# A change to a kernel

A Trainium2 kernel in raw Bass. Each change is traced through the code before it is run; then its result is given, and at the end why.

## The inputs

The reference program's inputs, by name, type and shape:

~~~text
x: float32 [2, 1024, 256]
ctx_768: float32 [2, 77, 192]
L0_attn_W_in: float32 [2064, 256]
L0_attn_b_in: float32 [2064]
L0_attn_in_ln_w: float32 [256]
L0_attn_in_ln_b: float32 [256]
L0_attn_W_out: float32 [256, 512]
L0_attn_out_ln_w: float32 [256]
L0_attn_out_ln_b: float32 [256]
L0_attn_smear_factor: float32 [16]
L0_attn_log_scale: float32 [16]
L0_xattn_Wq: float32 [256, 1024]
L0_xattn_Wk: float32 [192, 1024]
L0_xattn_Wv: float32 [192, 1024]
L0_xattn_Wout: float32 [1024, 256]
L0_xattn_bout: float32 [256]
L0_ffn_gate_w: bfloat16 [32, 256]
L0_ffn_bias: float32 [32]
L0_ffn_W1: bfloat16 [32, 256, 128]
L0_ffn_W3: bfloat16 [32, 256, 128]
L0_ffn_W2: bfloat16 [32, 128, 256]
L0_ffn_sw1: bfloat16 [128, 256]
L0_ffn_sw3: bfloat16 [128, 256]
L0_ffn_sw2: bfloat16 [256, 128]
L1_attn_Wq: float32 [256, 1024]
L1_attn_Wk: float32 [256, 256]
L1_attn_Wv: float32 [256, 256]
L1_attn_Wo: float32 [1024, 256]
L1_xattn_Wq: float32 [256, 256]
L1_xattn_bq: float32 [256]
L1_xattn_Wkv: float32 [512, 192]
L1_xattn_bkv: float32 [512]
L1_xattn_Wo: float32 [256, 256]
L1_xattn_bo: float32 [256]
L1_ffn_Ws1: float32 [256, 128]
L1_ffn_Ws2: float32 [128, 256]
L1_ffn_W1: float32 [8, 256, 128]
L1_ffn_W2: float32 [8, 128, 256]
L1_ffn_Wr: float32 [256, 8]
L2_attn_Wq: float32 [256, 256]
L2_attn_Wk: float32 [256, 256]
L2_attn_Wv: float32 [256, 256]
L2_attn_Wo: float32 [256, 256]
L2_xattn_Wq: float32 [256, 256]
L2_xattn_Wk: float32 [256, 192]
L2_xattn_Wv: float32 [256, 192]
L2_xattn_Wo: float32 [256, 256]
L2_xattn_bo: float32 [256]
L2_ffn_prototypes: float32 [32, 256]
L2_ffn_B: float32 [32, 16, 256]
L2_ffn_A: float32 [32, 256, 16]
L2_ffn_bias: float32 [32, 256]
L2_ffn_temp: float32 []
L3_attn_W_dq: float32 [128, 256]
L3_attn_W_uq: float32 [256, 128]
L3_attn_W_dkv: float32 [128, 256]
L3_attn_W_uk: float32 [256, 128]
L3_attn_W_uv: float32 [256, 128]
L3_attn_W_o: float32 [256, 256]
L3_xattn_g_x: float32 [256]
L3_xattn_b_x: float32 [256]
L3_xattn_g_c: float32 [192]
L3_xattn_b_c: float32 [192]
L3_xattn_Wq: float32 [256, 1024]
L3_xattn_Wk: float32 [192, 1024]
L3_xattn_Wv: float32 [192, 1024]
L3_xattn_Wo: float32 [1024, 256]
L3_ffn_ln_scale: float32 [256]
L3_ffn_ln_bias: float32 [256]
L3_ffn_attn_w: float32 [256, 256]
L3_ffn_attn_b: float32 [256]
L3_ffn_gate_w: float32 [8, 256]
L3_ffn_w1: float32 [8, 256, 1024]
L3_ffn_b1: float32 [8, 1024]
L3_ffn_w2: float32 [8, 1024, 256]
L3_ffn_b2: float32 [8, 256]
L3_ffn_next_w: float32 [256, 256]
L3_ffn_next_b: float32 [256]
~~~

## The kernel

This version passes the check below. Parts that the changes do not touch are left out, as marked.

~~~python
from contextlib import ExitStack, contextmanager
import concourse.bass as bass
from concourse import mybir
F32 = mybir.dt.float32
BF16 = mybir.dt.bfloat16
ALU = mybir.AluOpType
ACT = mybir.ActivationFunctionType
AX = mybir.AxisListType
P = 128
D = 256
DC = D // P
B, T = 2, 1024
N = B * T
NT = N // P
TB = T // P
# ... lines 16 to 21 left out
ds = bass.ds
# ... lines 23 to 30 left out
    def __init__(self, eng, sem, n, turn):
        self.eng, self.sem, self.n, self.turn, self.at = eng, sem, n, turn, 0
# ... lines 33 to 36 left out
    def value(self, at=None):
        return self.turn * self.n + (self.at if at is None else at)
    def wait(self, at=None):
# ... lines 40 to 43 left out
    def __init__(self, k, name):
        self.k, self.name, self.ctx, self.sems, self.s = k, name, ExitStack(), [], {}
    def sb(self, name, shape, dt=F32):
        return self.ctx.enter_context(self.k.nc.sbuf_tensor(f"{self.name}_{name}", shape, dt))
    def sem(self, name):
        s = self.k.nc.alloc_semaphore(f"{self.name}_{name}")
        self.sems.append(s)
        return s
    def sems_of(self, names):
        self.s.update({n: self.sem(n) for n in names.split()})
# ... lines 54 to 60 left out
def weight_rows(w, kc=None):
    return w.rearrange("(c p) n -> p c n", p=P)
class Tail:
    def __init__(self, ph, x_in, x_out, xt_out, bias=None, pre=None):
        self.ph, self.x_in, self.x_out, self.xt_out, self.bias, self.pre = ph, x_in, x_out, xt_out, bias, pre
# ... lines 66 to 81 left out
    def load(self, sp, g):
        ph = self.ph
        sp.wait_ge(ph.s["r_done"], g)
        sp.dma_start(self.xin[:], self.x_in[ds(g * GN, GN), :].rearrange("(t p) d -> p t d", p=P)).then_inc(ph.s["xin_ld"], 16)
    def store(self, pool, g):
        ph = self.ph
# ... lines 88 to 96 left out
    def _norm(self, dve, ch, g, n, src, dst, done=None):
        ph = self.ph
# ... lines 99 to 119 left out
        ph = self.ph
# ... lines 121 to 142 left out
        ph = self.ph
# ... lines 144 to 151 left out
        ph = self.ph
# ... lines 153 to 174 left out
            def _(sp):
                sp.dma_start(wb[:, 0, :], w_col).then_inc(ph.s["wb_ld"], 16)
                sp.dma_start(wb[:, 1, :], b_col).then_inc(ph.s["wb_ld"], 16)
                with sp.Fori(0, NG) as g:
                    sp.wait_ge(ph.s["xc_ready"], g)
                    sp.dma_start(xin[:, 0, :, :], x_in[ds(g * GN, GN), :].rearrange("(t p) d -> p t d", p=P)).then_inc(ph.s["xin_ld"], 16)
# ... lines 181 to 215 left out
            def _(pe):
                with pe.Fori(0, NG) as g:
                    pe.wait_ge(ph.s["xc_ready"], g + 1)
                    pe.wait_ge(ph.s["xts_ready"], g)
                    for c in range(DC):
                        for t in range(GT):
                            ins = pe.transpose(tp[:, c, t * P:(t + 1) * P], xc[:, t, c * P:(c + 1) * P], k.ident[:])
                    ins.then_inc(ph.s["turned"], 1)
            @block.gpsimd
            def _(pool):
                with pool.Fori(0, NG) as g:
                    pool.wait_ge(ph.s["xts_ready"], g + 1)
                    pool.dma_start(xnt_out[:, ds(g * GN, GN)].rearrange("(c p) t -> p c t", p=P), xts[:]).then_inc(ph.s["xt_st"], 16)
                pool.wait_ge(ph.s["xt_st"], 16 * NG)
class Unit:
    def __init__(self, tiles, scores, mask_at, maxima, exps, turns, values, group, first, last):
        self.tiles, self.scores, self.mask_at, self.maxima, self.exps = tiles, scores, mask_at, maxima, exps
        self.turns, self.values, self.group, self.first, self.last = turns, values, group, first, last
# ... lines 234 to 252 left out
        scores = [(j * step, n_blocks * M, t, kb[0] * M) for j, t in enumerate(tiles)]
        turns = [[(j * step + n * M, M, n * 512 + j * P) for j in range(GT)] for n in range(n_blocks)]
        values = [[(n * 512 + j * P, kb[n]) for n in range(n_blocks)] for j in range(GT)]
        exps = [(j, j * step, j * step + n_blocks * M) for j in range(GT)]
# ... lines 257 to 260 left out
def attention(k, name, units, heads, dk, dh, qt, kt, v_all, o_all, kv_of=1, n_keys=N, key_rows=P):
    nc = k.nc
    cross = units[0].mask_at is None
    HB = min(2, heads)
# ... lines 265 to 270 left out
    before = [sum(len(u.turns) for u in units[:i]) for i in range(U + 1)]
    G = before[-1]
    OG = units[-1].group + 1
    per = units[0].per
    with Phase(k, name) as ph:
        nslot = HB if small else 1
        qs = ph.sb("q", [kd, nslot, kc, N])
        ks = ph.sb("k", [kd, nslot, kc, n_keys])
        vs = ph.sb("v", [key_rows, HB, nblk, dh]) if small else None
        probs = ph.sb("probs", [P, 2, 1024])
        pt = ph.sb("pt", [P, 2, 1024])
        nmax = ph.sb("nmax", [P, 2, GT])
# ... lines 283 to 286 left out
        v_ready = [ph.sem(f"v_ready{p}") for p in range(HB)]
        S = [k.ps[:, 0:2, :].rearrange("p b c -> p (b c)"), k.ps[:, 2:4, :].rearrange("p b c -> p (b c)")]
        TP = [k.ps[:, 4, :], k.ps[:, 5, :]]
        O = [k.ps[:, 6, :], k.ps[:, 7, :]]
        steps = [(p, u) for p in range(HB) for u in range(U)]
        W = HB * U
        def groups_before(n):
            return (n // U) * G + before[n % U]
        with nc.Block() as block:
# ... lines 296 to 317 left out
                        pool.sem_inc(ph.s["passed"], 1)
# ... lines 319 to 321 left out
                pe.sem_inc(ph.s["values"], W)
# ... lines 323 to 376 left out
                act.sem_inc(ph.s["exps"], 2)
# ... lines 378 to 391 left out
            def _(dve):
                dve.sem_inc(ph.s["moved"], 2)
                dve.sem_inc(ph.s["normed"], 2)
                with times(dve, turns) as t:
                    base = t * W
                    def maximum(n):
# ... lines 398 to 400 left out
                        if cross:
                            w = u.maxima[0][1]
                            src = S[n % 2][:, 0:GT * u.step].rearrange("p (j c) -> p j c", j=GT)[:, :, 0:w]
# ... lines 404 to 407 left out
                    def move(n):
# ... lines 409 to 412 left out
                        for a, group in enumerate(u.turns):
                            dve.wait_ge(ph.s["turned"], t * (HB * G) + g0 + a + 1)
                            rows = group[0][1]
                            lo, w = group[0][2], len(group) * P
                            dve.tensor_copy(pt[0:rows, n % 2, lo:lo + w], TP[(g0 + a) % 2][0:rows, 0:w]).then_inc(ph.s["moved"], 1)
                    def norm(n):
# ... lines 419 to 428 left out
                        src = O[og % 2][:, 0:per * dh].rearrange("p (t d) -> p t d", d=dh)
                        h = t * HB + p
                        dst = o_all[:, tile0:tile0 + per, ds(h * dh, dh)]
                        dve.tensor_tensor(dst, src, rsum[:, og % 2, :, None].to_broadcast([P, per, dh]), ALU.mult).then_inc(ph.s["normed"], 1)
                    maximum(0)
                    for n in range(W):
                        if n + 1 < W:
                            maximum(n + 1)
                        move(n)
# ... lines 438 to 443 stand in the diff
    with Phase(k, name) as ph:
        tail_bias = ph.sb("bias", [P, D]) if bias is not None else None
        own = [ph.sb("ln_w", [P, D]), ph.sb("ln_b", [P, D])] if pre else None
        tail = Tail(ph, x_in, x_out, xt_out, tail_bias, own)
        w = ph.sb("w", [P, FC, D]) if wo is not None else None
# ... lines 449 to 451 left out
        n_ld = 16 * ((wo is not None) + (bias is not None) + 2 * bool(pre))
        TP = [k.ps[:, 0, :], k.ps[:, 1, :]]
        with nc.Block() as block:
# ... lines 455 to 466 left out
            def _(pool):
                with pool.Fori(0, NG) as g:
                    pool.wait_ge(ph.s["o_turned"] if wo is not None else ph.s["r_done"], g * FC if wo is not None else g)
                    src = o_all[:, ds(g * GT, GT), :]
# ... lines 471 to 508 left out
            def _(dve):
                if n_ld:
                    dve.wait_ge(ph.s["w_ld"], n_ld)
                with dve.Fori(0, NG) as g:
                    tail.vector(dve, g)
def l0_self_attention(k, x_in, x_out, xt_out):
    nc, a = k.nc, k.a
    H, E = 16, 512
    DH = E // H
    EC = E // P
    HPC = P // DH
    DK = DH + 2
    norm_columns(k, "l0n", x_in, k.xnt, a["L0_attn_in_ln_w"], a["L0_attn_in_ln_b"])
    qt, kt = k.dram("l0_qt", [H, DK, N]), k.dram("l0_kt", [H, DK, N])
    with ExitStack() as keep:
        v_all = keep.enter_context(nc.sbuf_tensor("l0_v_all", [P, NT, E], F32))
        o_all = keep.enter_context(nc.sbuf_tensor("l0_o_all", [P, NT, E], F32))
# ... lines 526 to 534 left out
            xs = ph.sb("xs", [P, DC, T])
            st = ph.sb("st", [P, 2, T])
# ... lines 537 to 667 left out
                            dve.tensor_tensor(v_all[:, ds(b * TB + j, 1), :], PV[:, None, :], brow[:, None, 0:E], ALU.add).then_inc(ph.s["v_ready"], 1)
# ... lines 669 to 674 left out
class Job:
    def __init__(self, parts, kind, scale=1.0, bias=None, dsts=None, n_dst=0, dst=None, needs=0):
        self.parts, self.kind, self.scale, self.bias, self.dsts, self.n_dst, self.dst, self.needs = \
            parts, kind, scale, bias, dsts, n_dst, dst, needs
def column_parts(w, xs, c):
    return [(h * 512, 512, [(w[:, d, c * P:(c + 1) * P], xs[:, d, h * 512:(h + 1) * 512]) for d in range(w.shape[1])])
            for h in range(T // 512)]
# ... lines 682 to 688 stand in the diff
    st = ph.sb("st", [P, 2, T])
# ... lines 690 to 696 stand in the diff
    firsts = [j for j in range(NJ) if jobs[j].kind == "first"]
    rows = [j for j in range(NJ) if jobs[j].kind == "rows"]
    R = len(firsts)
    out_of = [[sum(jobs[i].n_dst for i in range(j) if i % 2 == s and jobs[i].kind == "store") for j in range(NJ + 1)] for s in range(2)]
    with nc.Block() as block:
        @block.sync
        def _(sp):
            for dst, src in loads:
                sp.dma_start(dst, src).then_inc(ph.s["w_ld"], 16)
            with sp.Fori(0, B) as b:
# ... lines 707 to 720 stand in the diff
            if R:
                sp.wait_ge(ph.s["rstored"], 16 * B * R * 2 * jobs[firsts[0]].n_dst)
        @block.tensor
        def _(pe):
            pe.wait_ge(ph.s["w_ld"], 16 * len(loads))
            with pe.Fori(0, B) as b:
                pe.wait_ge(ph.s["x_ld"], 16 * b + 16)
                for j, job in enumerate(jobs):
# ... lines 729 to 734 left out
                    ins.then_inc(ph.s["jobs_done"], 1)
        @block.scalar
        def _(act):
            act.wait_ge(ph.s["w_ld"], 16 * len(loads))
# ... lines 739 to 749 stand in the diff
                        act.activation(job.dst, slot[j % 2], ACT.Identity, scale=job.scale, bias=bias).then_inc(ph.s["kept"], 1)
                        act.wait_ge(ph.s["kept"], b * len(keeps) + keeps.index(j) + 1)
                    else:
                        F = job.parts[0][1]
                        act.activation(job.dst(b), slot[j % 2].rearrange("p (t f) -> p t f", f=F), ACT.Copy).then_inc(ph.s["rows_done"], 1)
                        act.wait_ge(ph.s["rows_done"], b * len(rows) + rows.index(j) + 1)
# ... lines 756 to 762 stand in the diff
            with dve.Fori(0, B) as b:
                for n, j in enumerate(firsts):
                    for half, (f, o) in enumerate(((cos, sin), (sin, cos))):
                        dve.wait_ge(ph.s["jobs_done"], b * NJ + j + half + 1)
                        if half == 0:
                            dve.wait_ge(ph.s["rotated"], 2 * (b * R + n))
                        dve.tensor_tensor(tmp[:, 2 * half, :], slot[half], f[:], ALU.mult).then_inc(ph.s["mults"], 1)
# ... lines 770 to 775 stand in the diff
                return
# ... lines 777 to 787 stand in the diff
    nc, a = k.nc, k.a
# ... lines 789 to 795 stand in the diff
        with Phase(k, "l1p") as ph:
            w = ph.sb("w", [P, DC, FQ + 2 * FK])
# ... lines 798 to 815 stand in the diff
    qt, kt = k.dram("l2_qt", [1, D, N]), k.dram("l2_kt", [1, D, N])
    with ExitStack() as keep:
        v_all = keep.enter_context(nc.sbuf_tensor("l2_v_all", [P, NT, D], F32))
        o_all = keep.enter_context(nc.sbuf_tensor("l2_o_all", [P, NT, D], F32))
        with Phase(k, "l2p") as ph:
            w = ph.sb("w", [P, DC, 3 * D])
            xs = ph.sb("xs", [P, DC, T])
            jobs = [Job(column_parts(w, xs, c), "store", scale=D ** -0.5 if c < DC else 1.0, dsts=to_flat((qt, kt)[c // DC], c % DC), n_dst=1)
                    for c in range(2 * DC)]
            jobs += [Job(row_parts(w, xs, 2 * D, D, j), "rows", dst=lambda b, j=j: v_all[:, ds(b * TB + j, 4), :]) for j in range(0, TB, 4)]
            project_in(k, ph, k.xt, xs, jobs, [(w[:, :, i * D:(i + 1) * D], weight_rows(a[f"L2_attn_{m}"])) for i, m in enumerate(("Wq", "Wk", "Wv"))])
        attention(k, "l2a", causal_units(D), 1, D, D, qt, kt, v_all, o_all)
        project_out(k, "l2o", o_all, D, a["L2_attn_Wo"], x_in, x_out, xt_out)
# ... lines 829 to 835 stand in the diff
        k_eff = keep.enter_context(nc.sbuf_tensor("l3_k_eff", [P, 1, D], F32))
        v_eff = keep.enter_context(nc.sbuf_tensor("l3_v_eff", [P, 1, D], F32))
        with Phase(k, "l3e") as ph:
            ph.sems_of("w_ld prod copied")
            uq, uk, uv = (ph.sb(n, [P, DC, P]) for n in ("uq", "uk", "uv"))
# ... lines 841 to 843 left out
            with nc.Block() as block:
                @block.sync
                def _(sp):
                    for dst, src in ((uq, "W_uq"), (uk, "W_uk"), (uv, "W_uv"), (wo, "W_o")):
                        sp.dma_start(dst[:], weight_rows(a[f"L3_attn_{src}"])).then_inc(ph.s["w_ld"], 16)
                    sp.dma_start(dq[:], a["L3_attn_W_dq"]).then_inc(ph.s["w_ld"], 16)
# ... lines 850 to 861 left out
                def _(act):
                    for n, (dst, src) in enumerate(((inner[:], k.ps[:, 0, 0:P]), (v_eff[:, 0, :], k.ps[:, 1, 0:D]), (k_eff[:, 0, :], k.ps[:, 2, 0:D]))):
                        act.wait_ge(ph.s["prod"], n + 1)
                        act.activation(dst, src, ACT.Copy).then_inc(ph.s["copied"], 1)
                    act.wait_ge(ph.s["copied"], 3)
        with Phase(k, "l3p") as ph:
            w = ph.sb("w", [P, DC, 2 * P])
            uq = ph.sb("uq", [P, 1, D])
            xs = ph.sb("xs", [P, DC, T])
# ... lines 871 to 882 stand in the diff
    FC = F // P
    CR = CTX - P
    NM = B * M
    W = min(F, 512)
    with Phase(k, name) as ph:
# ... lines 888 to 892 left out
        st = ph.sb("st", [P, FC, NM])
        loads = [(wka[:], wk[0:P, :]), (wkb[:], wk[P:CTX, :]), (wva[:], wv[0:P, :]), (wvb[:], wv[P:CTX, :])]
# ... lines 895 to 898 left out
        else:
            rows = ph.sb("rows", [M, B, CTX])
# ... lines 901 to 910 left out
            def _(sp):
                for dst, src in loads:
                    sp.dma_start(dst, src).then_inc(ph.s["ld"], 16)
                sp.wait_ge(ph.s["k_moved"], FC)
                sp.dma_start(flat(kt).rearrange("(c p) n -> p c n", p=P), st[:]).then_inc(ph.s["k_st"], 16)
                sp.wait_ge(ph.s["k_st"], 16)
# ... lines 917 to 982 left out
def cross_attention(k, name, H, DH, x_in, x_out, xt_out, xq, wq, wk, wv, wo, scale, bq=None, bk=None, bv=None, bo=None,
                    norm=None, shared_keys=False):
    nc = k.nc
    F = H * DH
    FC = F // P
    qt, kt = k.dram(f"{name}_qt", [H, DH, N]), k.dram(f"{name}_kt", [H, DH, B * M])
    with ExitStack() as keep:
        v_all = keep.enter_context(nc.sbuf_tensor(f"{name}_v_all", [M, B, F], F32))
        o_all = keep.enter_context(nc.sbuf_tensor(f"{name}_o_all", [P, NT, F], F32))
# ... lines 992 to 994 left out
            xs = ph.sb("xs", [P, DC, T])
# ... lines 996 to 1001 left out
                    def _(sp):
                        sp.dma_start(b_q[:], bq).then_inc(ph.s["b_ld"], 16)
                    @block.vector
                    def _(dve):
                        dve.wait_ge(ph.s["b_ld"], 16)
                        dve.tensor_scalar(b_s[:], b_q[:], scale, None, ALU.mult).then_inc(ph.s["b_scaled"], 1)
                        dve.wait_ge(ph.s["b_scaled"], 1)
# ... lines 1009 to 1015 left out
    H, DH = 8, 128
# ... lines 1017 to 1059 left out
        xt_all = ph.sb("xt", [P, DC, N])
        wgb, wg = ph.sb("wgb", [P, DC, E], BF16), ph.sb("wg", [P, DC, E])
        bias = ph.sb("bias", [P, E])
        before = ph.sb("before", [P, P])
        ones = ph.sb("ones", [P, P])
        sc, sel, mask = ph.sb("sc", [P, NT, E]), ph.sb("sel", [P, NT, E]), ph.sb("mask", [P, NT, E])
        by_expert, resets, upto = ph.sb("by_expert", [P, E, NT]), ph.sb("resets", [P, E, NT]), ph.sb("upto", [P, E, NT])
        earlier = ph.sb("earlier", [P, NT, E])
# ... lines 1068 to 1075 left out
            def _(sp):
                sp.dma_start(wgb[:], weight_rows(a["L0_ffn_gate_w"])).then_inc(ph.s["ld"], 16)
                sp.dma_start(bias[:], a["L0_ffn_bias"]).then_inc(ph.s["ld"], 16)
                sp.dma_start(before[:], a["c_before"]).then_inc(ph.s["ld"], 16)
                sp.dma_start(xt_all[:], weight_rows(k.xt)).then_inc(ph.s["ld"], 16)
# ... lines 1081 to 1089 left out
                pool.tensor_copy(wg[:], wgb[:]).then_inc(ph.s["conv"], 1)
# ... lines 1091 to 1103 left out
            def _(act):
                act.wait_ge(ph.s["logits_done"], 1)
                act.activation(sc[:], logits, ACT.Sigmoid).then_inc(ph.s["sc_ready"], 1)
# ... lines 1107 to 1137 left out
        xt_all = ph.sb("xt", [P, DC, N])
# ... lines 1139 to 1148 left out
            def _(sp):
                sp.dma_start(wg[:], weight_rows(a["L1_ffn_Wr"])).then_inc(ph.s["ld"], 16)
                sp.dma_start(xt_all[:], weight_rows(k.xt)).then_inc(ph.s["ld"], 16)
            @block.gpsimd
            def _(pool):
                pool.memset(tmp[4][:], 1.0).then_inc(ph.s["conv"], 1)
                pool.wait_ge(ph.s["conv"], 1)
                pool.memset(tmp[4][:, :, 0:1], 0.0).then_inc(ph.s["conv"], 1)
            @block.tensor
            def _(pe):
                pe.wait_ge(ph.s["ld"], 32)
                for t in range(NT):
                    for d in range(DC):
                        ins = pe.matmul(logits[:, t, :], xt_all[:, d, t * P:(t + 1) * P], wg[:, d, :], start=d == 0, stop=d == DC - 1)
                ins.then_inc(ph.s["logits_done"], 1)
            @block.scalar
            def _(act):
                act.wait_ge(ph.s["gap_ready"], 1)
                act.activation(ex[:], gap[:], ACT.Exp).then_inc(ph.s["ex_ready"], 1)
# ... lines 1168 to 1195 left out
def experts(k, name, E, acc, gates, w1, w2, w3=None, half=False):
    nc = k.nc
    I = P
    gated = w3 is not None
    mats = [m for m in (w1, w3) if m is not None]
    NM = len(mats)
    with Phase(k, name) as ph:
        xt_all = ph.sb("xt", [P, DC, N])
# ... lines 1204 to 1208 left out
        w_ld = [ph.sem("w_ld0"), ph.sem("w_ld1")]
# ... lines 1210 to 1212 left out
        first = wh if half else wf
# ... lines 1214 to 1222 left out
        with nc.Block() as block:
# ... lines 1224 to 1246 left out
                        pool.sem_inc(ph.s["passed"], 1)
# ... lines 1248 to 1285 left out
            def _(dve):
# ... lines 1287 to 1289 left out
                for e, n in turns(dve):
                    W = NG * n
# ... lines 1292 to 1336 left out
        xt_all = ph.sb("xt", [P, DC, N])
# ... lines 1338 to 1345 left out
        mask = ph.sb("mask", [P, NT, E])
# ... lines 1347 to 1354 left out
            def _(sp):
                sp.dma_start(pt[:], weight_rows(a["L2_ffn_prototypes"])).then_inc(ph.s["ld"], 16)
                sp.dma_start(temp[:, 0:1], a["L2_ffn_temp"]).then_inc(ph.s["ld"], 16)
                sp.dma_start(xt_all[:], weight_rows(k.xt)).then_inc(ph.s["ld"], 16)
                sp.dma_start(xr[:], k.x_now.rearrange("(t p) d -> p t d", p=P)).then_inc(ph.s["xr_ld"], 16)
            @block.gpsimd
            def _(pool):
                pool.memset(ones[:], 1.0).then_inc(ph.s["conv"], 1)
                pool.memset(tmp[4][:], 1.0).then_inc(ph.s["conv"], 1)
                pool.wait_ge(ph.s["conv"], 2)
                pool.memset(tmp[4][:, :, 0:1], 0.0).then_inc(ph.s["conv"], 1)
# ... lines 1366 to 1432 left out
def l2_feed_forward(k, x_in, x_out, xt_out):
    nc, a = k.nc, k.a
    E, R = 32, 16
    ER = E * R
    RC = ER // P
# ... lines 1438 to 1444 left out
            xs = ph.sb("xs", [P, DC, GN])
            low = ph.sb("low", [P, 2, ER])
# ... lines 1447 to 1452 left out
                def _(sp):
                    for dst, src in ((wb[:], weight_rows(a["L2_ffn_B"])), (wa[:], weight_rows(a["L2_ffn_A"])), (bias[:], a["L2_ffn_bias"])):
                        sp.dma_start(dst, src).then_inc(ph.s["w_ld"], 16)
                    with sp.Fori(0, NG) as g:
                        sp.wait_ge(ph.s["low_done"], GT * g)
                        sp.dma_start(xs[:], k.xt[:, ds(g * GN, GN)].rearrange("(c p) t -> p c t", p=P)).then_inc(ph.s["xs_ld"], 16)
                        tail.load(sp, g)
                @block.gpsimd
                def _(pool):
                    with pool.Fori(0, NG) as g:
                        pool.wait_ge(ph.s["y_ready"], g)
                        pool.tensor_copy(wrow[:], wts[:, ds(g * GT, GT), :]).then_inc(ph.s["wrow_ready"], 1)
                        tail.store(pool, g)
                    tail.finish(pool)
# ... lines 1467 to 1471 left out
                        def lower(j):
                            pe.wait_ge(ph.s["weighted"], GT * g + max(j - 1, 0))
                            for d in range(DC):
                                ins = pe.matmul(k.ps[:, j % 2, :], xs[:, d, j * P:(j + 1) * P], wb[:, d, :], start=d == 0, stop=d == DC - 1)
                            ins.then_inc(ph.s["low_done"], 1)
# ... lines 1477 to 1516 left out
def l3_feed_forward(k, x_in, x_out, xt_out):
# ... lines 1518 to 1520 left out
    TW = 2 * P
    norm_columns(k, "f3n", x_in, k.xnt, a["L3_ffn_ln_scale"], a["L3_ffn_ln_bias"])
    with ExitStack() as keep:
        y_all = keep.enter_context(nc.sbuf_tensor("f3_y_all", [P, NT, D], F32))
        with Phase(k, "f3") as ph:
# ... lines 1526 to 1537 left out
            with nc.Block() as block:
# ... lines 1539 to 1602 left out
                def _(dve):
                    dve.wait_ge(ph.s["c_ld"], 64)
                    with dve.Fori(0, E // 2) as t:
                        for s in range(2):
# ... lines 1607 to 1619 left out
                            dve.tensor_tensor(pre[:], k.ps[:, 6, :].rearrange("p (j d) -> p j d", d=D), bnx[:, None, :].to_broadcast([P, 2, D]), ALU.add).then_inc(ph.s["pre_ready"], 1)
        project_out(k, "f3o", y_all, D, None, x_in, x_out, xt_out)
class Kernel:
    def __init__(self, nc, a):
        self.nc, self.a = nc, a
        self.ps = nc.alloc_psum_tensor("ps", [P, 8, 512], F32)
# ... lines 1626 to 1631 stand in the diff
    def dram(self, name, shape, dt=F32):
        return self.nc.dram_tensor(name, tuple(shape), dt).ap()
def constants(k):
    nc = k.nc
    with Phase(k, "const") as ph:
        ph.sems_of("ld conv")
        idf = ph.sb("idf", [P, 2, P])
        with nc.Block() as block:
            @block.sync
# ... lines 1641 to 1653 stand in the diff
    k = Kernel(nc, a)
    constants(k)
    x = a["x"]
    for n, stage in enumerate(stages):
        last = n == len(stages) - 1
# ... lines 1659 to 1661 left out
def layouts(i):
# ... lines 1663 to 1665 left out
    def rows(v, n=P):
# ... lines 1667 to 1669 left out
    def kv(w, n):
        return w.reshape((16, 2, 16) + w.shape[1:])[:, n].reshape((256,) + w.shape[1:])
    freq = np.float32(1.0) / np.float32(10000.0) ** (np.arange(0, 64, 2, dtype=np.float32) / np.float32(64))
    angle = np.tile(freq, 4)[:, None] * np.arange(T, dtype=np.float32)[None, :]
    rope = [(f(angle.astype(np.float64)) * 64 ** -0.25).astype(np.float32) for f in (np.cos, np.sin)]
    c = {k: np.asarray(v) for k, v in i.items()}
# ... lines 1676 to 1681 stand in the diff
        "L0_attn_W_in": c["L0_attn_W_in"].T,
        "L0_attn_b_col": cols(c["L0_attn_b_in"][:1024]),
        "L0_attn_b_y": c["L0_attn_b_in"][2048:].reshape(16, 1),
        "L0_attn_b_row": rows(c["L0_attn_b_in"][1024:2048]),
# ... lines 1686 to 1761 left out
~~~

## The check

Each version is built for the chip and then run in the instruction-level simulator with its race detector on. The run must end, and the outputs must be finite and agree with the reference within bounds. A version can fail by a data race, a semaphore race, a deadlock, NaN or inf, wrong values, a read of memory that it has not written, or a refusal by the build. The simulator fills memory that was never written with NaN and refuses most reads of bytes that still belong to an earlier tile.

## Change 1, to the kernel above

~~~diff
--- before.py
+++ after.py
@@ -438,6 +438,207 @@
                         if n:
                             norm(n - 1)
                     norm(W - 1)
+F16 = mybir.dt.float16
+class Stack:
+    def __init__(self, dh, q_parts, k_parts, rows, max_rows, m0, m_row, m_chunk, q_fill=1.0):
+        self.dh, self.q_parts, self.k_parts, self.rows, self.max_rows = dh, q_parts, k_parts, rows, max_rows
+        self.m0, self.m_row, self.m_chunk, self.q_fill = m0, m_row, m_chunk, q_fill
+STACK_32 = Stack(32, [(0, 0, "h"), (0, 32, "h"), (0, 64, "l")], [(0, 0, "h"), (0, 32, "l"), (0, 64, "h")], [104], 102, 96, 102, 0)
+STACK_16 = Stack(16, [(0, 0, "h"), (0, 16, "h"), (0, 32, "l"), (0, 48, "l")], [(0, 0, "h"), (0, 16, "l"), (0, 32, "h"), (0, 48, "l")],
+                 [68], 66, 64, 66, 0, q_fill=0.0)
+STACK_64 = Stack(64, [(0, 0, "h"), (0, 64, "h"), (1, 0, "l")], [(0, 0, "h"), (0, 64, "l"), (1, 0, "h")], [128, 66], 128, 64, 64, 1)
+HU = 4
+QC = 512
+def causal_attention(k, name, H, stack, q, kk, v_all, o_all, kv_of=1, q_pos=None, k_pos=None):
+    nc = k.nc
+    dh = stack.dh
+    V1 = dh + 1
+    C = len(stack.rows)
+    R = stack.m_row
+    NA = NT + 1
+    GQ = QC // P
+    blocks = [(b, c, j) for b in range(B) for c in range(T // QC) for j in range((c + 1) * GQ)]
+    NB = len(blocks)
+    OG = B * T // QC
+    group_of = [b * (T // QC) + c for b, c, j in blocks]
+    last_of = [max(n for n in range(NB) if group_of[n] == g) for g in range(OG)]
+    n_ld = len(stack.q_parts) + len(stack.k_parts) + (2 if q_pos is not None else 0)
+    assert NB % 4 == 0 and (HU * NA) % 2 == 0 and H % HU == 0 and H > HU and kv_of in (1, HU)
+    order, a = [], 0
+    for n in range(NB):
+        order.append(("second", n))
+        while a < NA and a * (NB - 4) < (n + 1) * NA:
+            order.append(("first", a))
+            a += 1
+    with Phase(k, name) as ph:
+        qs = ph.sb("qs", [P, HU, C, N], F16)
+        ks = ph.sb("ks", [P, HU, C, N], F16)
+        vs = ph.sb("vs", [P, 2, NT, V1])
+        probs = ph.sb("probs", [P, 4, QC])
+        nmax = ph.sb("nmax", [P, 2, NT])
+        mh, ml = ph.sb("mh", [NT, 2, P], F16), ph.sb("ml", [NT, 2, P], F16)
+        rinv = ph.sb("rinv", [P, 2, GQ])
+        ph.sems_of("filled a_done maxed split b_done exps values o_moved v_ready passed loading recips")
+        qk_ld = [ph.sem(f"qk_ld{p}") for p in range(HU)]
+        m_ld = [ph.sem(f"m_ld{p}") for p in range(HU)]
+        SA = [k.ps[:, 2 * i:2 * i + 2, :].rearrange("p b c -> p (b c)") for i in range(2)]
+        SB = [k.ps[:, 4, :], k.ps[:, 5, :]]
+        O = [k.ps[:, 6 + i, 0:GQ * V1].rearrange("p (t d) -> p t d", d=V1) for i in range(2)]
+        s = ph.s
+        def heads(eng):
+            with eng.Fori(0, H // HU - 1) as t:
+                for p in range(HU):
+                    yield t, p, True, True
+            for p in range(HU):
+                yield H // HU - 1, p, p < HU - 1, p < HU - 2
+        with nc.Block() as block:
+            @block.sync
+            def _(sp):
+                def load(h, t, p):
+                    sp.wait_ge(s["values"], NB * h + NB)
+                    sp.sem_inc(s["loading"], 1)
+                    kv = h if kv_of == 1 else t
+                    for dst, parts, src, head in ((qs, stack.q_parts, q, h), (ks, stack.k_parts, kk, kv)):
+                        for c, r0, part in parts:
+                            of_heads = src[part].rearrange("(h d) n -> h d n", d=dh)
+                            sp.dma_start(dst[r0:r0 + dh, p, c, :], of_heads[ds(head, 1)].rearrange("h d n -> (h d) n")).then_inc(qk_ld[p], 16)
+                    if q_pos is not None:
+                        sp.dma_start(qs[99:102, p, 0, :], q_pos[ds(h, 1)].rearrange("h r n -> (h r) n")).then_inc(qk_ld[p], 16)
+                        sp.dma_start(ks[96:99, p, 0, :], k_pos[ds(h, 1)].rearrange("h r n -> (h r) n")).then_inc(qk_ld[p], 16)
+                def maximum_rows(h, p):
+                    sp.wait_ge(s["maxed"], NA * h + NA + 2)
+                    for i, m in enumerate((mh, ml)):
+                        sp.dma_start(qs[R + i:R + i + 1, p, stack.m_chunk, :], m[:, p % 2, :]).then_inc(m_ld[p], 16)
+                sp.wait_ge(s["filled"], 2 * HU)
+                load(0, 0, 0)
+                load(1, 0, 1)
+                maximum_rows(0, 0)
+                for t, p, more, more2 in heads(sp):
+                    h = t * HU + p
+                    if more2:
+                        load(h + 2, t + (p + 2) // HU, (p + 2) % HU)
+                    if more:
+                        maximum_rows(h + 1, (p + 1) % HU)
+            @block.gpsimd
+            def _(pool):
+                for p in range(HU):
+                    pool.memset(qs[stack.m0:R + 2, p, stack.m_chunk, :], stack.q_fill).then_inc(s["filled"], 1)
+                    pool.memset(ks[stack.m0:R + 2, p, stack.m_chunk, :], 1.0).then_inc(s["filled"], 1)
+                pool.wait_ge(s["filled"], 2 * HU)
+                pool.memset(vs[:], 1.0).then_inc(s["filled"], 1)
+                pool.wait_ge(s["filled"], 2 * HU + 1)
+                def head_values(h, t, p):
+                    kv = h if kv_of == 1 else t
+                    pool.wait_ge(s["values"], NB * h + 3 * NB)
+                    pool.sem_inc(s["passed"], 1)
+                    pool.tensor_copy(vs[:, p % 2, :, 0:dh], v_all[:, :, ds(kv * dh, dh)]).then_inc(s["v_ready"], 1)
+                head_values(0, 0, 0)
+                head_values(1, 0, 1)
+                for t, p, more, more2 in heads(pool):
+                    if more2:
+                        head_values(t * HU + p + 2, t + (p + 2) // HU, (p + 2) % HU)
+            @block.tensor
+            def _(pe):
+                def first(h, t, p, i):
+                    sa = SA[(p * NA + i) % 2]
+                    if i == 0:
+                        pe.wait_ge(qk_ld[p], 16 * n_ld * t + 16 * n_ld)
+                    if i < NT:
+                        pe.wait_ge(s["maxed"], NA * h + i + 1)
+                        b, j = i // TB, i % TB
+                        w = (j + 1) * P
+                        for c0 in range(0, w, 512):
+                            cw = min(512, w - c0)
+                            pe.matmul(sa[:, c0:c0 + cw], qs[0:stack.max_rows, p, 0, i * P:(i + 1) * P],
+                                      ks[0:stack.max_rows, p, 0, b * T + c0:b * T + c0 + cw], start=True, stop=c0 + cw < w)
+                        ins = pe.matmul(sa[:, j * P:w], k.ident_b[:], k.mask[:], start=False, stop=True)
+                    else:
+                        pe.wait_ge(s["maxed"], NA * h + NT + 2)
+                        ins = pe.transpose(sa[0:NT, 0:P], nmax[:, p % 2, :], k.ident[:])
+                    ins.then_inc(s["a_done"], 1)
+                def scores(h, t, p, n):
+                    b, c, j = blocks[n]
+                    if n == 0:
+                        pe.wait_ge(m_ld[p], 32 * t + 32)
+                    pe.wait_ge(s["exps"], NB * h + n + 1)
+                    off = max(0, j * P - c * QC)
+                    w = QC - off
+                    q0, k0 = b * T + c * QC + off, b * T + j * P
+                    diagonal = j * P >= c * QC
+                    for d, r in enumerate(stack.rows):
+                        ins = pe.matmul(SB[n % 2][:, 0:w], ks[0:r, p, d, k0:k0 + P], qs[0:r, p, d, q0:q0 + w], start=d == 0,
+                                        stop=d == C - 1 and not diagonal)
+                    if diagonal:
+                        ins = pe.matmul(SB[n % 2][:, 0:P], k.ident_b[:], k.mask_t[:], start=False, stop=True)
+                    ins.then_inc(s["b_done"], 1)
+                def values(h, p, n):
+                    b, c, j = blocks[n]
+                    g = group_of[n]
+                    if n == 0:
+                        pe.wait_ge(s["v_ready"], h + 1)
+                    pe.wait_ge(s["exps"], NB * h + n + 3)
+                    if j == 0:
+                        pe.wait_ge(s["o_moved"], OG * h + g + 1)
+                    i0 = max(0, j - c * GQ)
+                    for i in range(i0, GQ):
+                        ins = pe.matmul(O[g % 2][:, i, :], probs[:, n % 4, (i - i0) * P:(i - i0 + 1) * P], vs[:, p % 2, b * TB + j, :],
+                                        start=j == 0 and i == 0, stop=n == last_of[g] and i == GQ - 1)
+                    ins.then_inc(s["values"], 1)
+                pe.sem_inc(s["values"], 4 * NB)
+                for i in range(NA):
+                    first(0, 0, 0, i)
+                for t, p, more, more2 in heads(pe):
+                    h = t * HU + p
+                    scores(h, t, p, 0)
+                    for what, n in order:
+                        if what == "second":
+                            if n + 1 < NB:
+                                scores(h, t, p, n + 1)
+                            if n:
+                                values(h, p, n - 1)
+                        elif more:
+                            first(h + 1, t + (p + 1) // HU, (p + 1) % HU, n)
+                    values(h, p, NB - 1)
+            @block.scalar
+            def _(act):
+                act.sem_inc(s["exps"], 2)
+                for t, p, more, more2 in heads(act):
+                    h = t * HU + p
+                    for n, (b, c, j) in enumerate(blocks):
+                        act.wait_ge(s["b_done"], NB * h + n + 1)
+                        act.wait_ge(s["values"], NB * h + 4 * NB + n - 3)
+                        w = QC - max(0, j * P - c * QC)
+                        act.activation(probs[:, n % 4, 0:w], SB[n % 2][:, 0:w], ACT.Exp).then_inc(s["exps"], 1)
+            @block.vector
+            def _(dve):
+                def first(h, p, i):
+                    sa = SA[(p * NA + i) % 2]
+                    dve.wait_ge(s["a_done"], NA * h + i + 1)
+                    if i < NT:
+                        dve.tensor_reduce(nmax[:, p % 2, i:i + 1], sa[:, 0:(i % TB + 1) * P], AX.X, ALU.max, negate=True).then_inc(s["maxed"], 1)
+                    else:
+                        dve.tensor_copy(mh[:, p % 2, :], sa[0:NT, 0:P]).then_inc(s["split"], 1)
+                        dve.wait_ge(s["split"], h + 1)
+                        dve.tensor_tensor(ml[:, p % 2, :], sa[0:NT, 0:P], mh[:, p % 2, :], ALU.subtract).then_inc(s["maxed"], 1)
+                def output(h, g):
+                    dve.wait_ge(s["values"], NB * h + 4 * NB + last_of[g] + 1)
+                    dve.reciprocal(rinv[:, g % 2, :], O[g % 2][:, :, dh]).then_inc(s["recips"], 1)
+                    dve.wait_ge(s["recips"], OG * h + g + 1)
+                    dve.tensor_tensor(o_all[:, g * GQ:(g + 1) * GQ, ds(h * dh, dh)], O[g % 2][:, :, 0:dh],
+                                      rinv[:, g % 2, :, None].to_broadcast([P, GQ, dh]), ALU.mult).then_inc(s["o_moved"], 1)
+                dve.sem_inc(s["maxed"], 2)
+                dve.sem_inc(s["o_moved"], 2)
+                for i in range(NA):
+                    first(0, 0, i)
+                for t, p, more, more2 in heads(dve):
+                    h = t * HU + p
+                    for what, n in order:
+                        if what == "second":
+                            if n >= 2 and n - 2 in last_of:
+                                output(h, last_of.index(n - 2))
+                        elif more:
+                            first(h + 1, (p + 1) % HU, n)
+                    output(h, OG - 1)
 def project_out(k, name, o_all, F, wo, x_in, x_out, xt_out, bias=None, pre=None, gate=None):
     nc = k.nc
     FC = F // P
@@ -682,7 +883,7 @@
 def row_parts(w, xs, c0, F, j0):
     return [(i * F, F, [(xs[:, d, (j0 + i) * P:(j0 + i + 1) * P], w[:, d, c0:c0 + F]) for d in range(w.shape[1])])
             for i in range(1024 // F)]
-def project_in(k, ph, xt, xs, jobs, loads, rope=None):
+def project_in(k, ph, xt, xs, jobs, loads, rope=None, split=False):
     nc = k.nc
     NJ = len(jobs)
     assert NJ % 2 == 0
@@ -690,7 +891,8 @@
     tmp = ph.sb("tmp", [P, 4, T]) if rope else None
     freed = [ph.sem("freed0"), ph.sem("freed1")]
     stored = [ph.sem("stored0"), ph.sem("stored1")]
-    ph.sems_of("w_ld x_ld jobs_done staged kept rows_done mults rotated rstored")
+    his, los = (ph.sb("his", [P, 2, T], F16), ph.sb("los", [P, 2, T], F16)) if split else (None, None)
+    ph.sems_of("hi_done lo_done w_ld x_ld jobs_done staged kept rows_done mults rotated rstored")
     slot = [k.ps[:, 0:2, :].rearrange("p b c -> p (b c)"), k.ps[:, 2:4, :].rearrange("p b c -> p (b c)")]
     stores = [j for j in range(NJ) if jobs[j].kind == "store"]
     keeps = [j for j in range(NJ) if jobs[j].kind == "keep"]
@@ -707,14 +909,16 @@
                 sp.wait_ge(ph.s["jobs_done"], b * NJ)
                 sp.dma_start(xs[:], xt[:, ds(b * T, T)].rearrange("(c p) t -> p c t", p=P)).then_inc(ph.s["x_ld"], 16)
                 for n, j in enumerate(stores):
-                    sp.wait_ge(ph.s["staged"], b * len(stores) + n + 1)
-                    for r0, r1, dst in jobs[j].dsts(b):
-                        sp.dma_start(dst, st[r0:r1, j % 2, :]).then_inc(stored[j % 2], 16)
+                    sp.wait_ge(ph.s["lo_done"] if split else ph.s["staged"], b * len(stores) + n + 1)
+                    for r0, r1, *dst in jobs[j].dsts(b):
+                        for stage, d in zip((his, los) if split else (st,), dst):
+                            sp.dma_start(d, stage[r0:r1, j % 2, :]).then_inc(stored[j % 2], 16)
                 for n, j in enumerate(firsts):
-                    sp.wait_ge(ph.s["rotated"], 2 * (b * R + n) + 2)
                     for half in range(2):
-                        for r0, r1, dst in jobs[j + half].dsts(b):
-                            sp.dma_start(dst, st[r0:r1, half, :]).then_inc(ph.s["rstored"], 16)
+                        sp.wait_ge(ph.s["lo_done"], 2 * (b * R + n) + half + 1)
+                        for r0, r1, *dst in jobs[j + half].dsts(b):
+                            for stage, d in zip((his, los), dst):
+                                sp.dma_start(d, stage[r0:r1, half, :]).then_inc(ph.s["rstored"], 16)
             for s in range(2):
                 if out_of[s][NJ]:
                     sp.wait_ge(stored[s], 16 * B * out_of[s][NJ])
@@ -739,11 +943,19 @@
             with act.Fori(0, B) as b:
                 for j, job in enumerate(jobs):
                     if job.kind in ("first", "second"):
+                        if job.kind == "second":
+                            for half in range(2):
+                                r = b * R + firsts.index(j - 1)
+                                act.wait_ge(ph.s["rotated"], 2 * r + half + 1)
+                                act.wait_ge(ph.s["rstored"], 16 * 2 * job.n_dst * r)
+                                act.activation(his[:, half, :], st[:, half, :], ACT.Copy).then_inc(ph.s["hi_done"], 1)
                         continue
                     act.wait_ge(ph.s["jobs_done"], b * NJ + j + 1)
                     bias = 0.0 if job.bias is None else job.bias
                     if job.kind == "store":
                         act.wait_ge(stored[j % 2], 16 * (b * out_of[j % 2][NJ] + out_of[j % 2][j]))
+                        if split:
+                            act.activation(his[:, j % 2, :], slot[j % 2], ACT.Identity, scale=job.scale, bias=bias).then_inc(ph.s["hi_done"], 1)
                         act.activation(st[:, j % 2, :], slot[j % 2], ACT.Identity, scale=job.scale, bias=bias).then_inc(ph.s["staged"], 1)
                         act.wait_ge(ph.s["staged"], b * len(stores) + stores.index(j) + 1)
                     elif job.kind == "keep":
@@ -756,7 +968,15 @@
                     act.sem_inc(freed[j % 2], 1)
         @block.vector
         def _(dve):
+            def lower(n, half):
+                dve.wait_ge(ph.s["hi_done"], n + 1)
+                dve.tensor_tensor(los[:, half, :], st[:, half, :], his[:, half, :], ALU.subtract).then_inc(ph.s["lo_done"], 1)
             if not R:
+                if split:
+                    with dve.Fori(0, B) as b:
+                        for n, j in enumerate(stores):
+                            dve.wait_ge(ph.s["staged"], b * len(stores) + n + 1)
+                            lower(b * len(stores) + n, j % 2)
                 return
             cos, sin = rope
             dve.wait_ge(ph.s["w_ld"], 16 * len(loads))
@@ -770,6 +990,8 @@
                         dve.tensor_tensor(tmp[:, 2 * half + 1, :], slot[half], o[:], ALU.mult).then_inc(freed[half], 1)
                     dve.wait_ge(freed[1], b * (NJ // 2) + (j + 1) // 2 + 1)
                     dve.sem_inc(ph.s["mults"], 1)
+                    for half in range(2):
+                        lower(2 * (b * R + n) + half, half)
         @block.gpsimd
         def _(pool):
             if not R:
@@ -777,11 +999,15 @@
             with pool.Fori(0, B) as b:
                 for n, j in enumerate(firsts):
                     pool.wait_ge(ph.s["mults"], 3 * (b * R + n) + 3)
-                    pool.wait_ge(ph.s["rstored"], 16 * 2 * jobs[j].n_dst * (b * R + n))
+                    pool.wait_ge(ph.s["lo_done"], 2 * (b * R + n))
                     pool.tensor_tensor(st[:, 0, :], tmp[:, 0, :], tmp[:, 2, :], ALU.subtract).then_inc(ph.s["rotated"], 1)
                     pool.tensor_tensor(st[:, 1, :], tmp[:, 1, :], tmp[:, 3, :], ALU.add).then_inc(ph.s["rotated"], 1)
 def flat(dram):
     return dram.rearrange("h d n -> (h d) n")
+def halves_of(k, name, rows):
+    return {part: k.dram(f"{name}_{part}", [rows, N], F16) for part in "hl"}
+def to_halves(pair, c):
+    return lambda b: [(0, P) + tuple(pair[x][c * P:(c + 1) * P, ds(b * T, T)] for x in "hl")]
 def to_flat(dram, c):
     return lambda b: [(0, P, flat(dram)[c * P:(c + 1) * P, ds(b * T, T)])]
 def l1_self_attention(k, x_in, x_out, xt_out):
@@ -789,7 +1015,7 @@
     H, KV, DH = 16, 4, 64
     HF = DH // 2
     FQ, FK = H * DH, KV * DH
-    qt, kt = k.dram("l1_qt", [H, DH, N]), k.dram("l1_kt", [KV, DH, N])
+    qt, kt = halves_of(k, "l1_q", FQ), halves_of(k, "l1_k", FK)
     with ExitStack() as keep:
         v_all = keep.enter_context(nc.sbuf_tensor("l1_v_all", [P, NT, FK], F32))
         o_all = keep.enter_context(nc.sbuf_tensor("l1_o_all", [P, NT, FQ], F32))
@@ -798,18 +1024,22 @@
             cos, sin = ph.sb("cos", [P, T]), ph.sb("sin", [P, T])
             xs = ph.sb("xs", [P, DC, T])
             jobs = []
-            def halves(dram, g, half):
-                return lambda b: [(h * HF, (h + 1) * HF, dram[4 * g + h, half * HF:(half + 1) * HF, ds(b * T, T)]) for h in range(4)]
+            def halves(pair, g, half):
+                def dsts(b):
+                    r = [(4 * g + h) * DH + half * HF for h in range(4)]
+                    return [(h * HF, (h + 1) * HF) + tuple(pair[x][r[h]:r[h] + HF, ds(b * T, T)] for x in "hl") for h in range(4)]
+                return dsts
             for dram, n, c0 in ((qt, FQ // (2 * P), 0), (kt, FK // (2 * P), FQ // P)):
                 for g in range(n):
                     for half, kind in enumerate(("first", "second")):
-                        jobs.append(Job(column_parts(w, xs, c0 + 2 * g + half), kind, dsts=halves(dram, g, half), n_dst=4))
+                        jobs.append(Job(column_parts(w, xs, c0 + 2 * g + half), kind, dsts=halves(dram, g, half), n_dst=8))
             for j in range(0, TB, 4):
                 jobs.append(Job(row_parts(w, xs, FQ + FK, FK, j), "rows", dst=lambda b, j=j: v_all[:, ds(b * TB + j, 4), :]))
             project_in(k, ph, k.xt, xs, jobs,
                        [(w[:, :, 0:FQ], weight_rows(a["L1_attn_Wq"])), (w[:, :, FQ:FQ + FK], weight_rows(a["L1_attn_Wk"])),
-                        (w[:, :, FQ + FK:], weight_rows(a["L1_attn_Wv"])), (cos[:], a["c_cos"]), (sin[:], a["c_sin"])], (cos, sin))
-        attention(k, "l1a", causal_units(DH), H, DH, DH, qt, kt, v_all, o_all, kv_of=H // KV)
+                        (w[:, :, FQ + FK:], weight_rows(a["L1_attn_Wv"])), (cos[:], a["c_cos"]), (sin[:], a["c_sin"])], (cos, sin),
+                       split=True)
+        causal_attention(k, "l1a", H, STACK_64, qt, kt, v_all, o_all, kv_of=H // KV)
         project_out(k, "l1o", o_all, FQ, a["L1_attn_Wo"], x_in, x_out, xt_out)
 def l2_self_attention(k, x_in, x_out, xt_out):
     nc, a = k.nc, k.a
@@ -829,7 +1059,7 @@
 def l3_self_attention(k, x_in, x_out, xt_out):
     nc, a = k.nc, k.a
     H, DH = 16, 16
-    qt, kt = k.dram("l3_qt", [H, DH, N]), k.dram("l3_kt", [H, DH, N])
+    qt, kt = halves_of(k, "l3_q", D), halves_of(k, "l3_k", D)
     with ExitStack() as keep:
         v_all = keep.enter_context(nc.sbuf_tensor("l3_v_all", [P, NT, D], F32))
         o_all = keep.enter_context(nc.sbuf_tensor("l3_o_all", [P, NT, D], F32))
@@ -871,12 +1101,12 @@
             lat = ph.sb("lat", [P, 2, T])
             low, latent = lat[:, 0:1, :], lat[:, 1:2, :]
             jobs = [Job(column_parts(w, xs, c), "keep", dst=lat[:, c, :]) for c in range(2)]
-            jobs += [Job(column_parts(uq, low, c), "store", scale=DH ** -0.5, dsts=to_flat(qt, c), n_dst=1, needs=2) for c in range(2)]
-            jobs += [Job(column_parts(k_eff, latent, c), "store", dsts=to_flat(kt, c), n_dst=1, needs=2) for c in range(2)]
+            jobs += [Job(column_parts(uq, low, c), "store", scale=DH ** -0.5, dsts=to_halves(qt, c), n_dst=2, needs=2) for c in range(2)]
+            jobs += [Job(column_parts(k_eff, latent, c), "store", dsts=to_halves(kt, c), n_dst=2, needs=2) for c in range(2)]
             jobs += [Job(row_parts(v_eff, latent, 0, D, j), "rows", dst=lambda b, j=j: v_all[:, ds(b * TB + j, 4), :], needs=2) for j in range(0, TB, 4)]
             project_in(k, ph, k.xt, xs, jobs, [(w[:, :, 0:P], weight_rows(a["L3_attn_W_dq_T"])), (w[:, :, P:], weight_rows(a["L3_attn_W_dkv"])),
-                                               (uq[:, 0, :], a["L3_attn_W_uq_T"])])
-        attention(k, "l3a", causal_units(DH), H, DH, DH, qt, kt, v_all, o_all)
+                                               (uq[:, 0, :], a["L3_attn_W_uq_T"])], split=True)
+        causal_attention(k, "l3a", H, STACK_16, qt, kt, v_all, o_all)
         project_out(k, "l3o", o_all, D, None, x_in, x_out, xt_out)
 def context(k, name, kt, v_all, F, wk, wv, bk=None, bv=None, norm=None):
     nc, a = k.nc, k.a
@@ -1626,6 +1856,7 @@
         self.ident = nc.alloc_sbuf_tensor("ident", [P, P], F32)
         self.ident_b = nc.alloc_sbuf_tensor("ident_b", [P, P], BF16)
         self.mask = nc.alloc_sbuf_tensor("mask", [P, P], BF16)
+        self.mask_t = nc.alloc_sbuf_tensor("mask_t", [P, P], BF16)
         self.x = [self.dram("x0", [N, D]), self.dram("x1", [N, D])]
         self.xt = self.dram("xt", [D, N])
         self.xnt = self.dram("xnt", [D, N])
@@ -1641,13 +1872,15 @@
             def _(sp):
                 sp.dma_start(k.ident[:], k.a["c_ident"]).then_inc(ph.s["ld"], 16)
                 sp.dma_start(idf[:, 0, :], k.a["c_mask"]).then_inc(ph.s["ld"], 16)
-                sp.wait_ge(ph.s["ld"], 32)
+                sp.dma_start(idf[:, 1, :], k.a["c_mask_t"]).then_inc(ph.s["ld"], 16)
+                sp.wait_ge(ph.s["ld"], 48)
             @block.vector
             def _(dve):
-                dve.wait_ge(ph.s["ld"], 32)
+                dve.wait_ge(ph.s["ld"], 48)
                 dve.tensor_copy(k.ident_b[:], k.ident[:]).then_inc(ph.s["conv"], 1)
                 dve.tensor_copy(k.mask[:], idf[:, 0, :]).then_inc(ph.s["conv"], 1)
-                dve.wait_ge(ph.s["conv"], 2)
+                dve.tensor_copy(k.mask_t[:], idf[:, 1, :]).then_inc(ph.s["conv"], 1)
+                dve.wait_ge(ph.s["conv"], 3)
 STAGES = [l0_self_attention, l0_cross_attention, l0_feed_forward, l1_self_attention, l1_cross_attention, l1_feed_forward,
           l2_self_attention, l2_cross_attention, l2_feed_forward, l3_self_attention, l3_cross_attention, l3_feed_forward]
 def build(nc, a, out, stages):
@@ -1676,6 +1909,7 @@
     r = {
         "c_ident": np.eye(P, dtype=np.float32),
         "c_mask": np.where(np.arange(P)[None, :] > np.arange(P)[:, None], np.float32(-1e30), np.float32(0)),
+        "c_mask_t": np.where(np.arange(P)[:, None] > np.arange(P)[None, :], np.float32(-1e30), np.float32(0)),
         "x": c["x"].reshape(N, D),
         "L0_attn_in_ln_w": cols(c["L0_attn_in_ln_w"]),
         "L0_attn_in_ln_b": cols(c["L0_attn_in_ln_b"]),
~~~

### Trace

1. Hunks in order.
 - New `causal_attention` and `Stack`: f16 tiles `qs`, `ks`; `vs`, `probs`, `nmax`, `mh`, `ml`, `rinv`; PSUM banks 0-3 (`SA`), 4-5 (`SB`), 6-7 (`O`); twelve named semaphores plus `qk_ld`, `m_ld`.
 - `project_in`: `split`, tiles `his`/`los`, semaphores `hi_done`/`lo_done`; the sync, scalar, vector and pool waits change.
 - `halves_of`, `to_halves`: f16 DRAM pairs.
 - l1: `n_dst=8`, `STACK_64`. l3: `n_dst=2`, `STACK_16`.
 - `k.mask_t`, `c_mask_t`; the `ld` count becomes 48.

2. Constants. Three DMAs of 16 give 48, which both waits require. `idf` is `[P, 2, P]`, so index 1 exists. `conv` reaches 3. `c_mask_t[p, col]` is -1e30 where p > col, that is key after query.

3. `project_in` with rope, l1: R=5, NJ=12. Pair r makes 2 halves × 4 heads × 2 stages = 16 DMAs, 256 increments; `16 * 2 * job.n_dst * r` = 256r, and the final wait 16·2·5·2·8 = 2560 equals the total. Can `his` be overwritten while it is stored? ACT waits `rstored` ≥ 256r before writing, so no. Can `los`? `lower` waits `hi_done`, which lies behind the same wait. `st` is rewritten by the pool after `lo_done` ≥ 2r, which follows both the ACT read and the DVE read of the previous pair.

4. Does that cycle lock? For pair 0: DVE increments `mults` to 3, then waits `hi_done` 1. Pool sees 3 and `lo_done` ≥ 0, and raises `rotated` to 2. ACT, at job 1, sees `rotated` 1 and copies. DVE lowers, `lo_done` becomes 1, and sync stores half 0. For pair 4 the same holds, with ACT held only by stores of pair 3, whose `lo_done` is past. The rows jobs follow on ACT; their `freed` increments are untouched. It advances.

5. `project_in` without rope, l3: stores are jobs 2..5, two per slot, `n_dst=2`. Each `dsts` entry gives two DMAs through `zip((his, los), dst)`. For job 4, `out_of[0][4]` = 2, so ACT waits `stored[0]` ≥ 32(+64b), after both DMAs of job 2; these come after `lo_done`, hence after DVE's read of `st`. `st`, `his` and `los` are all protected. PSUM is freed after `staged`; the `his` read is earlier on ACT, a strict FIFO by the Trainium skill's PSUM page, and `staged` sits on the later instruction. Unsplit callers still zip `(st,)` with one destination.

6. Rows of the stacks. `STACK_64`: chunk 0 rows 0:128 are filled by two parts; chunk 1 rows 0:64 by the low or high part, 64:66 by memset, with `qs` 64:66 then overwritten by `mh`, `ml`. Scores give qh·kh + qh·kl + ql·kh + maximum. `STACK_16`: rows 0:64 from four parts, 64:68 memset, `max_rows` 66 reads zeros times ones in 64:66. Every row read is written. `filled` ≥ 8 cannot be met by the `vs` memset, since pool itself waits for 8 first.

7. Counts: NB=24, NA=17, OG=4. `first` waits `maxed` ≥ 17h+i+1 with 2 pre-added, so item i-2 has been reduced; slots alternate and 68 per turn is even. At i=16 the wait 17h+18 means all sixteen reductions are complete before the transpose. `maximum_rows` waits 17h+19, the subtract included.

8. `scores` n waits `exps` ≥ 24h+n+1, real count 24h+n-1: bank n%2 is free. `values` n waits real 24h+n+1: its exponentials exist. ACT waits real `values` 24h+n-3, freeing `probs[n % 4]`. `o_moved` ≥ 4h+g+1 means output g-2 is out of `O[g % 2]`. For n=0, n=12 (group 2, needing output 0) and n=23 these hold.

9. Slot reuse. `load(h)` waits 24h+24, real 24(h-3): heads up to h-4 are finished, and slot p belongs to h-4. `head_values(h)` waits real 24(h-1), so h-2 is done with `vs[p % 2]`. Is `mh` overwritten by head h+2 while head h's row DMA reads it? DVE needs `a_done` of PE's head h+2 transpose, issued after PE waited `m_ld` for head h+1, and before that for head h. Ordered. `qk_ld` and `m_ld` are waited only at full sets, and the next set starts after head h finishes.

10. Deadlock. Order places the last `first` (a=16) at n=18, as 320 < 19·17. PE head h+1 needs `m_ld`, hence `maxed` of head h+1, which DVE completes within head h; before it lies `output(h, 2)` at n=17, needing values 15, which PE issues at second 16. DVE's output(h,1) at n=13 needs values 11, issued at second 12. Sync's `load(h+2)` needs heads up to h-2 only. The preloaded 96 covers `load(0)` to `load(3)`.

11. PSUM accumulation. `start=j == 0 and i == 0` clears the whole bank's written bits (the Trainium skill's PSUM page), so i=1..3 at j=0 overwrite and later j add. No other group shares the bank. The widest tile is 4·65 = 260 columns, inside a bank. The mask matmul at `j * P:w` stays in the last bank of `SA`. For a diagonal block the first 128 columns are queries of tile j, matching `mask_t` and `(i - i0) * P`.

12. Operands. Each matmul has both operands f16, bf16 or f32; the transpose is f32 into f32 PSUM. Pool touches only SBUF. `O[..][:, :, dh]` and the product each read one PSUM operand. The row DMA moves 16×128 into 1×2048: equal counts, row-major order matching tile·128 + query. The Trainium skill speaks of sides split differently between DRAM tensors; the builder's shape check is not visible.

13. Space in l1: `qs`+`ks` 65536, `vs` 8320, `probs` 8192, small tiles about 1200, `v_all` 16384, `o_all` 65536: about 165 KB, well below 208 KiB with small constants.

14. Values: hi+lo keeps about 22 bits; the omitted low·low term and the approximate maximum in `STACK_64` cancel or are tiny, because `vs` column `dh` sums the same exponentials.

15. Weighing: no fault was found. The riskiest access is the row DMA into `qs[R + i...]` with unequal shapes; its timing is closed by `sp.wait_ge(s["maxed"], NA * h + NA + 2)` and `pe.wait_ge(m_ld[p], 32 * t + 32)`. The version is expected to pass; a builder refusal is the main remaining doubt.

Verdict before the run: it passes the check (chance of passing: 77 in 100).

### Result

The version passed the check.

## Why change 1 passed

A near version failed with a data race:

~~~text
RaceCondition: Serialization hazard (Pool instruction with Q7 core 0 writing SBUF partitions 64-79 then Pool instruction with Q7 core 4 writing SBUF partitions 64-79): the earlier instruction is Pool instruction #149 and engine Pool is only synchronized with Pool instructions through #141 when the current instruction issues; two Q7 cores both reading, or both writing, the same 16 SBUF partitions at the same time can corrupt data and hang the Pool engine (seen on trn2 hardware). Make the Pool engine wait for the earlier instruction's completion before it issues the current one.
Earlier instruction:
[cut]
~~~

From that version to this one (the hunks that bear on the fault; 3 others are left out):

~~~diff
--- before.py
+++ after.py
@@ -523,4 +525,5 @@
                     pool.memset(qs[stack.m0:R + 2, p, stack.m_chunk, :], stack.q_fill).then_inc(s["filled"], 1)
                     pool.memset(ks[stack.m0:R + 2, p, stack.m_chunk, :], 1.0).then_inc(s["filled"], 1)
+                pool.wait_ge(s["filled"], 2 * HU)
                 pool.memset(vs[:], 1.0).then_inc(s["filled"], 1)
                 pool.wait_ge(s["filled"], 2 * HU + 1)
~~~

The place most likely to break is the start of the Pool block. `pool.memset(qs[stack.m0:R + 2, ...])` and its `ks` partner start at partition 64 in both stacks used (`m0` is 64), so core 0 handles 64-79. `pool.memset(vs[:], 1.0)` starts at partition 0, so core 4 handles 64-79. Different tiles, but two Q7 cores writing the same 16 partitions.

The line that keeps it right is the `pool.wait_ge(s["filled"], 2 * HU)` before the `vs` memset: all eight fills complete before it issues.

The near version lacked only that wait at this place. Its message fits: core 0, then core 4, both writing 64-79. Synchronized through #141 with #149 the earlier instruction leaves exactly eight, the number of fills. So #149 is likely the last `ks` fill and the later instruction likely the `vs` memset; the listing is cut.

The deciding rule, two Q7 cores both reading, or both writing, the same 16 partitions without a wait for the earlier instruction's completion, comes from the message. The Trainium skill's GPSIMD page supports its basis: consecutive Pool instructions are not a barrier between cores. The fills among themselves share a start, so the same core serves them. The copies into `vs` start at 0, like the memset, and follow the wait for `2 * HU + 1`.

On a chip. No chip run of this version is shown, and a pass in the simulator leaves that open.

The trace in hindsight. The forecast was right. No single step decided it; steps 3 to 11 closed the orderings one by one, and their counts recompute. Step 6 quoted the right wait but only as a count matter, "`filled` ≥ 8 cannot be met by the `vs` memset"; the Q7 core overlap was never asked about, and step 12's "Pool touches only SBUF" passed it by. Step 15 therefore named another access as riskiest.

One statement is false. Step 11: "stays in the last bank of `SA`"; for j = 0 to 3 the columns `j * P:w` lie within 0 to 511, the first of its two banks.

The pass settles step 12's doubt about the row DMA's unequal shapes, and the builder refusal feared in step 15.

To carry over. When Pool instructions with different start partitions follow one another, map each one's Q7 cores from its own start partition and look for a completion wait wherever two different cores write the same 16 partitions, even in different tiles.
